# A change to a kernel

A Trainium2 kernel in Tile for eight cores. Each change is traced through the code before it is run; then its result is given, and at the end why.

## The inputs

From the reference program:

~~~python
kernel_name = 'mk_conv_seq_d1_conv_nchw512_r2_c1aab3'
_drawn_inputs = setup_float32
def setup_float32(seed: int=0):
    np.random.seed(seed)
    _w = jnp.asarray
    def _rec_inputs():
        import jax
        import jax.numpy as jnp
        _gk = jax.random.key(0)
        x = 7.22e-05 + 1 * jax.random.normal(jax.random.fold_in(_gk, 1), (4, 256, 32, 32), jnp.float32)
        return x
    x = _rec_inputs()
    def _L0_conv_setup():
        import jax, jax.numpy as jnp
        import numpy as np
        C = 256
        CQK = C // 8
        key = jax.random.key(0)
        ks = jax.random.split(key, 7)
        s = 0.02
        x = jax.random.normal(ks[0], (4, C, 32, 32), dtype=jnp.float32)
        Wq = jax.random.normal(ks[1], (CQK, C), dtype=jnp.float32) * s
        bq = jnp.zeros((CQK,), dtype=jnp.float32)
        Wk = jax.random.normal(ks[2], (CQK, C), dtype=jnp.float32) * s
        bk = jnp.zeros((CQK,), dtype=jnp.float32)
        Wv = jax.random.normal(ks[3], (C, C), dtype=jnp.float32) * s
        bv = jnp.zeros((C,), dtype=jnp.float32)
        return {'x': x, 'Wq': Wq, 'bq': bq, 'Wk': Wk, 'bk': bk, 'Wv': Wv, 'bv': bv}
    _L0_conv_all = _L0_conv_setup()
    _L0_conv_in = {k: v for k, v in _L0_conv_all.items() if k in ('Wq', 'bq', 'Wk', 'bk', 'Wv', 'bv')}
    del _L0_conv_all
    return {'x': x, 'L0_conv_Wq': _L0_conv_in['Wq'], 'L0_conv_bq': _L0_conv_in['bq'], 'L0_conv_Wk': _L0_conv_in['Wk'], 'L0_conv_bk': _L0_conv_in['bk'], 'L0_conv_Wv': _L0_conv_in['Wv'], 'L0_conv_bv': _L0_conv_in['bv']}
def setup_float32(seed=0):
    import zlib
    import numpy as np
    out = dict(_drawn_inputs(seed))
    spreads = {'L0_conv_bq': (0.0, 0.8), 'L0_conv_bk': (0.0, 0.8), 'L0_conv_bv': (0.0, 0.1)}
    factors = {'L0_conv_Wq': 4.268, 'L0_conv_Wk': 4.042, 'L0_conv_Wv': 3.241}
    for name, (base, spread) in spreads.items():
        noise = np.random.default_rng([zlib.crc32(name.encode()), seed]).standard_normal(out[name].shape)
        drawn = base * np.exp(spread * noise) if base else spread * noise
        out[name] = jnp.asarray(drawn.astype(out[name].dtype))
    for name, factor in factors.items():
        out[name] = (out[name] * factor).astype(out[name].dtype)
    return out
def setup_inputs():
    return {k: jnp.asarray(v).astype(jnp.bfloat16) for k, v in setup_float32(0).items()}
~~~

## The kernel

This version passes the check below.

~~~python
import concourse.bass as bass
from concourse import mybir
from concourse.libnrt import (
    PhysicalAddress,
    get_dma_mask_from_physical,
    logical_to_physical_core_id,
)
from concourse.masks import make_identity
P = 128
BF = mybir.dt.bfloat16
F32 = mybir.dt.float32
ACT = mybir.ActivationFunctionType
ALU = mybir.AluOpType
AX = mybir.AxisListType
ENG = mybir.EngineType
NT = 4
VW = 130
def input_shard_spec():
    return {
        "x": (("core_a", "core_b"), None, None, None),
        "L0_conv_Wv": ("hbm", None),
    }
def kernel(tc, ins, outs):
    nc = tc.nc
    x = ins["x"].rearrange("b (k p) h w -> p (b k) (h w)", p=P)
    out = outs[0].rearrange("b (k p) h w -> p (b k) (h w)", p=P).rearrange(
        "p a (t j) -> p a t j", t=NT
    )
    wq, wk, wv = ins["L0_conv_Wq"], ins["L0_conv_Wk"], ins["L0_conv_Wv"]
    bq, bk, bv = ins["L0_conv_bq"], ins["L0_conv_bk"], ins["L0_conv_bv"]
    def place(arm):
        rank = arm.logical % 8
        base = arm.logical - rank
        phys = [
            logical_to_physical_core_id(base + r, arm.node_id_4, trn_type="TRN2")
            for r in range(8)
        ]
        return rank, phys
    with (
        tc.sbuf_pool(name="sb", bufs=1) as sb,
        tc.sbuf_pool(name="wk", bufs=2) as wkp,
        tc.psum_pool(name="ps", bufs=1) as psp,
    ):
        x_sb = sb.tile([P, 2, 1024], BF, name="x_sb")
        wqk_sb = sb.tile([64, 256], BF, name="wqk_sb")
        wv_sb = sb.tile([P, 256], BF, name="wv_sb")
        bq_sb = sb.tile([32, 1], BF, name="bq_sb")
        bk_sb = sb.tile([P, 1], BF, name="bk_sb")
        bv_sb = sb.tile([P, 2], BF, name="bv_sb")
        bv32 = sb.tile([P, 2], F32, name="bv32")
        xb = sb.tile([P, 2, NT, P], F32, name="xb")
        own = [sb.tile([P, 2, 2, P], BF, name=f"own{i}") for i in range(NT)]
        recv = sb.tile([P, NT, 3, 2, 2, P], BF, name="recv")
        ident = sb.tile([P, P], BF, name="ident")
        warm = sb.tile([P, 512], BF, name="warm")
        wT = [sb.tile([P, P], BF, name=f"wT{k}") for k in range(2)]
        wvT = sb.tile([P, 2, P], BF, name="wvT")
        vT = sb.tile([P, 2, 8, VW], BF, name="vT")
        qd = sb.tile([P, NT, P], BF, name="qd")
        ka = sb.tile([P, 1024], BF, name="ka")
        junk = sb.tile([P, 512], BF, name="junk")
        with tc.collective(
            replica_groups=[list(range(8))],
            shared_outs=[recv[:], vT[:], *(t[:] for t in own)],
            sems=NT * 4 + 1,
        ) as cc:
            vsem = cc.sems[NT * 4]
            with tc.manual_schedule(
                engines={ENG.PE, ENG.Activation, ENG.DVE, ENG.SP, ENG.Pool}
            ):
                nc.sync.dma_start(out=x_sb[:, :, 0:512], in_=x[:, :, 0:512])
                nc.scalar.dma_start(out=wqk_sb[0:32, :], in_=wq[:, :])
                nc.sync.dma_start(out=wqk_sb[32:64, :], in_=wk[:, :])
                nc.sync.dma_start(out=x_sb[:, :, 512:1024], in_=x[:, :, 512:1024])
                nc.sync.dma_start(out=wv_sb[:], in_=wv[:, :])
                nc.vector.memset(warm[:], 0.0)
                nc.vector.memset(qd[0:96], 0.0)
                hv = nc.vector.partition_id() % 2
                ha = nc.scalar.partition_id() % 2
                tab = wkp.tile([P, 1], F32, name="tab")
                nc.scalar.activation(tab[:], warm[:, 0:1], ACT.Exp)
                make_identity(nc, ident[:])
                hg = nc.gpsimd.partition_id() % 2
                nc.gpsimd.dma_start(out=bk_sb[96:128, :], in_=bk[:].unsqueeze(1))
                nc.gpsimd.dma_start(out=bq_sb[:], in_=bq[:].unsqueeze(1))
                nc.gpsimd.dma_start(out=bv_sb[:], in_=bv[:].rearrange("(k p) -> p k", p=P))
                nc.gpsimd.memset(ka[0:96], -1.0)
                nc.gpsimd.memset(vT[:, 0, :, P:VW], 1.0)
                nc.gpsimd.tensor_copy(bv32[:], bv_sb[:])
                x_t = x_sb[:].rearrange("p k (t h i) -> p k t h i", t=NT, h=2)
                def residual(f, ch):
                    k = hg if ch == 0 else 1 - hg
                    nc.gpsimd.tensor_scalar(
                        xb[:, ch, 2 * f : 2 * f + 2, :],
                        x_t[:, bass.ds(k, 1), 2 * f : 2 * f + 2, bass.ds(hg, 1), :],
                        bv32[:, bass.ds(k, 1)],
                        None,
                        op0=ALU.add,
                    )
                def bank(i, shape, name, dt=F32):
                    return psp.tile(shape, dt, name=name, offset=2048 * i)
                pwm = bank(5, [P, 512], "pwm")
                for cols in (512, 512, 512, 512, 512, 256):
                    nc.tensor.matmul(
                        pwm[:, 0:cols], warm[:, 0:P], warm[:, 0:cols], start=True, stop=True
                    )
                pw = bank(1, [P, 2, 64], "pw", BF)
                for kc in range(2):
                    nc.tensor.transpose(
                        pw[:, kc, :], wqk_sb[:, kc * P : (kc + 1) * P], ident[0:64, 0:64]
                    )
                for kc in range(2):
                    nc.vector.tensor_copy(
                        wT[kc][:].rearrange("p (w g d) -> p w g d", w=2, g=2),
                        pw[:, kc, :]
                        .rearrange("p (w d) -> p w d", w=2)
                        .unsqueeze(2)
                        .to_broadcast([P, 2, 2, 32]),
                    )
                pqk = [bank(0, [P, 512], "pqk0"), bank(4, [P, 512], "pqk1")]
                def qk_mm(f):
                    for kc in range(2):
                        nc.tensor.matmul(
                            pqk[f][:],
                            wT[kc][:],
                            x_sb[:, kc, f * 512 : (f + 1) * 512],
                            start=kc == 0,
                            stop=kc == 1,
                        )
                def k_evac(f):
                    nc.scalar.activation(
                        ka[96:128, f * 512 : (f + 1) * 512],
                        pqk[f][96:128, :],
                        ACT.Identity,
                        bias=bk_sb[96:128, :],
                    )
                def q_cols(it, n, h):
                    f, t = it // 2, it % 2
                    src = pqk[f][0:32, :].rearrange("p (t h i) -> p t h i", t=2, h=2)[
                        :, t : t + n, bass.ds(h, 1), :
                    ]
                    return qd[96:128, it : it + n, :], src
                def s1_mm(it, h):
                    nc.tensor.matmul(
                        s1[it][:, h * 512 : (h + 1) * 512],
                        qd[:, it, :],
                        ka[:, h * 512 : (h + 1) * 512],
                        start=True,
                        stop=True,
                    )
                def v_proj(c):
                    pv = bank(6 + c, [P, 4, P], f"pv{c}")
                    for j in range(4):
                        jt = c * 4 + j
                        for kc in range(2):
                            nc.tensor.matmul(
                                pv[:, j, :],
                                x_sb[:, kc, jt * P : (jt + 1) * P],
                                wvT[:, kc, :],
                                start=kc == 0,
                                stop=kc == 1,
                            )
                    return pv
                def v_evac(c, pv):
                    nc.scalar.copy(vT[:, 0, c * 4 : (c + 1) * 4, 0:P], pv[:])
                row_max = {}
                s1, s2, e, acc, rec = {}, {}, {}, {}, {}
                def max_part(it, h):
                    src = s1[it][:, h * 512 : (h + 1) * 512]
                    if h == 0:
                        row_max[it] = wkp.tile([P, 2], F32, name="mh")
                        nc.vector.reduce_max(row_max[it][:, 0:1], src, axis=AX.X)
                    else:
                        nc.vector.tensor_scalar(
                            junk[:],
                            src,
                            row_max[it][:, 0:1],
                            None,
                            op0=ALU.max,
                            op1=ALU.max,
                            accum_out=row_max[it][:, 1:2],
                        )
                def full_max(it):
                    row_max[it] = wkp.tile([P, 2], F32, name="mh")
                    nc.vector.reduce_max(row_max[it][:, 1:2], s1[it][:], axis=AX.X)
                def make_diag(it):
                    m = row_max[it]
                    nc.vector.tensor_scalar(
                        qd[0:96, it, 0:96], ident[0:96, 0:96], m[0:96, 1:2], None, op0=ALU.mult
                    )
                    nc.vector.tensor_scalar(
                        qd[0:32, it, 96:128],
                        ident[96:128, 96:128],
                        m[96:128, 1:2],
                        None,
                        op0=ALU.mult,
                    )
                def sT_mm(it):
                    s2[it] = [bank(h, [P, 4, P], f"s2_{it}_{h}") for h in range(2)]
                    for jt in range(8):
                        nc.tensor.matmul(
                            s2[it][jt // 4][:, jt % 4, :],
                            ka[:, jt * P : (jt + 1) * P],
                            qd[:, it, :],
                            start=True,
                            stop=True,
                        )
                def exp(it, h):
                    if h == 0:
                        e[it] = wkp.tile([P, 8, P], BF, name="e")
                    nc.scalar.activation(e[it][:, h * 4 : (h + 1) * 4, :], s2[it][h][:], ACT.Exp)
                def av(it, ch):
                    if ch == 0:
                        acc[it] = [bank(2 + c, [P, 512], f"acc{it}_{c}") for c in range(2)]
                    n = P + 1 - ch
                    for jt in range(8):
                        nc.tensor.matmul(
                            acc[it][ch][:, 0:n],
                            e[it][:, jt, :],
                            vT[:, ch, jt, 0:n],
                            start=jt == 0,
                            stop=jt == 7,
                        )
                def recip(it):
                    rec[it] = wkp.tile([P, 1], F32, name="r")
                    nc.vector.reciprocal(rec[it][:], acc[it][0][:, P : P + 1])
                o = {}
                def scale(it, ch):
                    o[it, ch] = wkp.tile([P, P], BF, name=f"o{ch}")
                    nc.scalar.activation(
                        o[it, ch][:], acc[it][ch][:, 0:P], ACT.Copy, scale=rec[it][:]
                    )
                def pT(it, ch):
                    return acc[it][ch][:, 256:320].bitcast(BF)
                def out_t(it, ch):
                    nc.tensor.transpose(pT(it, ch), o[it, ch][:], ident[:])
                def finish(it, ch):
                    nc.vector.tensor_tensor(
                        own[it][:, ch, 0, :], pT(it, ch), xb[:, ch, it, :], op=ALU.add
                    )
                def add_bq(cols, eng):
                    dst, src = cols
                    if eng is nc.vector:
                        nc.vector.tensor_scalar(dst, src, bq_sb[:], None, op0=ALU.add)
                    else:
                        nc.scalar.activation(dst, src, ACT.Identity, bias=bq_sb[:])
                qk_mm(0)
                k_evac(0)
                pwv = bank(1, [P, 2, P], "pwv", BF)
                for kc in range(2):
                    nc.tensor.transpose(
                        pwv[:, kc, :], wv_sb[:, kc * P : (kc + 1) * P], ident[:]
                    )
                nc.vector.tensor_copy(wvT[:], pwv[:])
                qk_mm(1)
                add_bq(q_cols(0, 1, hv), nc.vector)
                add_bq(q_cols(1, 1, hv), nc.vector)
                k_evac(1)
                pv0 = v_proj(0)
                v_evac(0, pv0)
                s1[0] = bank(0, [P, 1024], "s1_0")
                s1_mm(0, 0)
                max_part(0, 0)
                residual(0, 0)
                residual(0, 1)
                pv1 = v_proj(1)
                add_bq(q_cols(2, 2, ha), nc.scalar)
                v_evac(1, pv1)
                s1_mm(0, 1)
                max_part(0, 1)
                s1[1] = bank(2, [P, 1024], "s1_1")
                s1_mm(1, 0)
                s1_mm(1, 1)
                s1[2] = bank(4, [P, 1024], "s1_2")
                s1_mm(2, 0)
                s1_mm(2, 1)
                for arm in tc.SwitchCoreId([ENG.Pool], n=256):
                    rank, phys = place(arm)
                    peer = rank ^ 1
                    pa = PhysicalAddress.from_phys(phys[peer])
                    mask = get_dma_mask_from_physical(phys[rank], phys[peer])
                    cc.remote_dma(
                        vT[:, 1].rearrange("p j c -> p (j c)"),
                        vT[:, 0].rearrange("p j c -> p (j c)"),
                        remote_sem=vsem,
                        pid=pa.pnc,
                        routing_id=pa.rid,
                        dma_engine_mask=mask,
                    )
                    cc.wait_inc(vsem, bin(mask).count("1"), acquire=[vT[:, 1]])
                residual(1, 0)
                residual(1, 1)
                make_diag(0)
                sT_mm(0)
                exp(0, 0)
                exp(0, 1)
                full_max(1)
                make_diag(1)
                s1[3] = bank(6, [P, 1024], "s1_3")
                s1_mm(3, 0)
                s1_mm(3, 1)
                av(0, 0)
                av(0, 1)
                sT_mm(1)
                max_part(2, 0)
                recip(0)
                scale(0, 0)
                scale(0, 1)
                exp(1, 0)
                exp(1, 1)
                max_part(2, 1)
                make_diag(2)
                out_t(0, 0)
                out_t(0, 1)
                finish(0, 0)
                finish(0, 1)
                sT_mm(2)
                av(1, 0)
                av(1, 1)
                max_part(3, 0)
                recip(1)
                scale(1, 0)
                scale(1, 1)
                exp(2, 0)
                exp(2, 1)
                max_part(3, 1)
                make_diag(3)
                out_t(1, 0)
                out_t(1, 1)
                finish(1, 0)
                finish(1, 1)
                sT_mm(3)
                av(2, 0)
                av(2, 1)
                recip(2)
                scale(2, 0)
                scale(2, 1)
                exp(3, 0)
                exp(3, 1)
                out_t(2, 0)
                out_t(2, 1)
                finish(2, 0)
                finish(2, 1)
                av(3, 0)
                av(3, 1)
                recip(3)
                scale(3, 0)
                scale(3, 1)
                out_t(3, 0)
                out_t(3, 1)
                finish(3, 0)
                finish(3, 1)
            for arm in tc.SwitchCoreId([ENG.Pool, ENG.SP], n=256):
                rank, phys = place(arm)
                masks = [get_dma_mask_from_physical(phys[r], phys[0]) for r in range(1, 8)]
                if rank == 0:
                    cc.wait_entry_barrier(synchronizes=[recv[:], *(t[:] for t in own)])
                    for it in range(NT):
                        for b in (0, 2, 1, 3):
                            src = own[it][:] if b == 0 else recv[:, it, b - 1]
                            n_in = 2 * sum(
                                bin(masks[r - 1]).count("1") for r in (2 * b, 2 * b + 1) if r
                            )
                            cc.wait_inc(cc.sems[it * 4 + b], n_in, acquire=[src])
                            nc.sync.dma_start(
                                out=out[:, 2 * b : 2 * b + 2, it],
                                in_=src.rearrange("p k h i -> p k (h i)"),
                            )
                else:
                    pa = PhysicalAddress.from_phys(phys[0])
                    for it in range(NT):
                        b, h = rank // 2, rank % 2
                        for ch in range(2):
                            k = ch ^ h
                            cc.remote_dma(
                                own[it][:, k, 1, :] if b == 0 else recv[:, it, b - 1, k, h, :],
                                own[it][:, ch, 0, :],
                                remote_sem=cc.sems[it * 4 + b],
                                pid=pa.pnc,
                                routing_id=pa.rid,
                                dma_engine_mask=masks[rank - 1],
                            )
~~~

## The check

Each version is built for the chip and then run in the instruction-level simulator with its race detector on. The run must end, and the outputs must be finite and agree with the reference within bounds. A version can fail by a data race, a semaphore race, a deadlock, NaN or inf, wrong values, a read of memory that it has not written, or a refusal by the build. The simulator fills memory that was never written with NaN and refuses most reads of bytes that still belong to an earlier tile. Tile gives a tile its slot at its first write; tiles of one tag take their slots in the order in which the code first writes them, while other ready work may be reordered; a deadlock over slots is found when the kernel is built.

## Change 1, to the kernel above

~~~diff
--- before.py
+++ after.py
@@ -79,11 +79,11 @@
                 ha = nc.scalar.partition_id() % 2
                 tab = wkp.tile([P, 1], F32, name="tab")
                 nc.scalar.activation(tab[:], warm[:, 0:1], ACT.Exp)
+                nc.gpsimd.dma_start(out=bk_sb[96:128, :], in_=bk[:].unsqueeze(1))
                 make_identity(nc, ident[:])
-                hg = nc.gpsimd.partition_id() % 2
-                nc.gpsimd.dma_start(out=bk_sb[96:128, :], in_=bk[:].unsqueeze(1))
                 nc.gpsimd.dma_start(out=bq_sb[:], in_=bq[:].unsqueeze(1))
                 nc.gpsimd.dma_start(out=bv_sb[:], in_=bv[:].rearrange("(k p) -> p k", p=P))
+                hg = nc.gpsimd.partition_id() % 2
                 nc.gpsimd.memset(ka[0:96], -1.0)
                 nc.gpsimd.memset(vT[:, 0, :, P:VW], 1.0)
                 nc.gpsimd.tensor_copy(bv32[:], bv_sb[:])
@@ -140,9 +140,13 @@
                         :, t : t + n, bass.ds(h, 1), :
                     ]
                     return qd[96:128, it : it + n, :], src
+                def s1_half(it, h):
+                    if isinstance(s1[it], list):
+                        return s1[it][h][:]
+                    return s1[it][:, h * 512 : (h + 1) * 512]
                 def s1_mm(it, h):
                     nc.tensor.matmul(
-                        s1[it][:, h * 512 : (h + 1) * 512],
+                        s1_half(it, h),
                         qd[:, it, :],
                         ka[:, h * 512 : (h + 1) * 512],
                         start=True,
@@ -166,7 +170,7 @@
                 row_max = {}
                 s1, s2, e, acc, rec = {}, {}, {}, {}, {}
                 def max_part(it, h):
-                    src = s1[it][:, h * 512 : (h + 1) * 512]
+                    src = s1_half(it, h)
                     if h == 0:
                         row_max[it] = wkp.tile([P, 2], F32, name="mh")
                         nc.vector.reduce_max(row_max[it][:, 0:1], src, axis=AX.X)
@@ -196,7 +200,7 @@
                         op0=ALU.mult,
                     )
                 def sT_mm(it):
-                    s2[it] = [bank(h, [P, 4, P], f"s2_{it}_{h}") for h in range(2)]
+                    s2[it] = [bank(h + (4 if it == 2 else 0), [P, 4, P], f"s2_{it}_{h}") for h in range(2)]
                     for jt in range(8):
                         nc.tensor.matmul(
                             s2[it][jt // 4][:, jt % 4, :],
@@ -211,7 +215,7 @@
                     nc.scalar.activation(e[it][:, h * 4 : (h + 1) * 4, :], s2[it][h][:], ACT.Exp)
                 def av(it, ch):
                     if ch == 0:
-                        acc[it] = [bank(2 + c, [P, 512], f"acc{it}_{c}") for c in range(2)]
+                        acc[it] = [bank((2, 2, 6, 4)[it] + c, [P, 512], f"acc{it}_{c}") for c in range(2)]
                     n = P + 1 - ch
                     for jt in range(8):
                         nc.tensor.matmul(
@@ -253,21 +257,21 @@
                     )
                 nc.vector.tensor_copy(wvT[:], pwv[:])
                 qk_mm(1)
-                add_bq(q_cols(0, 1, hv), nc.vector)
-                add_bq(q_cols(1, 1, hv), nc.vector)
+                add_bq(q_cols(0, 2, hv), nc.vector)
                 k_evac(1)
                 pv0 = v_proj(0)
                 v_evac(0, pv0)
-                s1[0] = bank(0, [P, 1024], "s1_0")
+                add_bq(q_cols(2, 2, ha), nc.scalar)
+                s1[0] = [bank(h, [P, 512], f"s1_0_{h}") for h in range(2)]
                 s1_mm(0, 0)
                 max_part(0, 0)
+                s1_mm(0, 1)
+                max_part(0, 1)
                 residual(0, 0)
                 residual(0, 1)
+                residual(1, 0)
                 pv1 = v_proj(1)
-                add_bq(q_cols(2, 2, ha), nc.scalar)
                 v_evac(1, pv1)
-                s1_mm(0, 1)
-                max_part(0, 1)
                 s1[1] = bank(2, [P, 1024], "s1_1")
                 s1_mm(1, 0)
                 s1_mm(1, 1)
@@ -288,7 +292,6 @@
                         dma_engine_mask=mask,
                     )
                     cc.wait_inc(vsem, bin(mask).count("1"), acquire=[vT[:, 1]])
-                residual(1, 0)
                 residual(1, 1)
                 make_diag(0)
                 sT_mm(0)
@@ -301,11 +304,11 @@
                 s1_mm(3, 1)
                 av(0, 0)
                 av(0, 1)
-                sT_mm(1)
                 max_part(2, 0)
                 recip(0)
                 scale(0, 0)
                 scale(0, 1)
+                sT_mm(1)
                 exp(1, 0)
                 exp(1, 1)
                 max_part(2, 1)
@@ -315,35 +318,35 @@
                 finish(0, 0)
                 finish(0, 1)
                 sT_mm(2)
+                exp(2, 0)
+                exp(2, 1)
                 av(1, 0)
                 av(1, 1)
                 max_part(3, 0)
                 recip(1)
                 scale(1, 0)
                 scale(1, 1)
-                exp(2, 0)
-                exp(2, 1)
                 max_part(3, 1)
                 make_diag(3)
+                sT_mm(3)
+                exp(3, 0)
+                exp(3, 1)
                 out_t(1, 0)
                 out_t(1, 1)
                 finish(1, 0)
                 finish(1, 1)
-                sT_mm(3)
                 av(2, 0)
                 av(2, 1)
                 recip(2)
                 scale(2, 0)
                 scale(2, 1)
-                exp(3, 0)
-                exp(3, 1)
+                av(3, 0)
+                av(3, 1)
                 out_t(2, 0)
                 out_t(2, 1)
+                recip(3)
                 finish(2, 0)
                 finish(2, 1)
-                av(3, 0)
-                av(3, 1)
-                recip(3)
                 scale(3, 0)
                 scale(3, 1)
                 out_t(3, 0)
~~~

### Trace

1. The diff, in order:
- Pool queue: the `bk_sb` DMA goes ahead of `make_identity`, and `hg` goes after the three bias DMAs.
- `s1_half` is added; `s1_mm` and `max_part` index through it.
- `sT_mm`: `s2[2]` moves from banks 0, 1 to banks 4, 5.
- `av`: `acc` starts at bank 2, 2, 6, 4 for `it` 0 to 3.
- Two one-tile vector q additions become `q_cols(0, 2, hv)`; the scalar one follows `v_evac(0, pv0)`.
- `s1[0]` becomes two tiles, in banks 0 and 1; its second half and maximum precede `v_proj(1)`.
- `residual(1, 0)` precedes the remote DMA.
- `sT_mm(1)` is listed after `scale(0, 1)`; `exp(2, *)` precedes `av(1, *)`; `sT_mm(3)` and `exp(3, *)` precede `out_t(1, *)`; `av(3, *)` precedes `out_t(2, *)`; `recip(3)` precedes `finish(2, *)`.

2. Pool prologue. Is `hg` used before it exists? Its first use is `residual(0, 0)`, reached in the trace after `hg = nc.gpsimd.partition_id() % 2`. `def residual` only captures the name. The DMA into `bk_sb[96:128, :]` touches nothing of `ident`. `bv32` is still copied after the `bv_sb` DMA.

3. `s1_half`. The dictionary `s1` is assigned after this function's definition but before the first call, so the closure resolves. For `it` 0 it returns `s1[0][h][:]`, shape [128, 512]; for 1 to 3 it returns the slice of a [128, 1024] tile. `full_max(1)` uses `s1[1][it]`-free indexing, `s1[it][:]`, with `it` = 1, a single tile. No list reaches it.

4. The merged q addition. `f, t = 0, 0`, n = 2: destination `qd[96:128, 0:2, :]`, source columns t 0:2 of `pqk[0][0:32]` with one dynamic h, so 256 elements on each side. Is the singleton h dimension a problem on VectorE? The former n = 1 call already gave that engine a source with the extra dimension, and the n = 2 element order (t, then i) matches the destination. PSUM is the only tensor input; `bq_sb[:]` is a per-partition scalar on partitions 0 to 31. VectorE may read PSUM and writes bf16 to SBUF, so the operands are legal. `k_evac(0)` reads partitions 96 to 127 of that bank on ScalarE: another quadrant, and the Trainium skill's PSUM page says different quadrants of one bank do not collide.

5. The two `s1[0]` tiles. Bank 0 held `pqk0`, whose last readers are `k_evac(0)` and the merged addition; both are listed before `s1_mm(0, 0)`. Bank 1 held `pw` and then `pwv`, last read by `tensor_copy(wvT[:], pwv[:])`, also earlier. `s1_mm(0, 1)` reads `ka[:, 512:1024]`: rows 96 to 127 come from `k_evac(1)`, rows 0 to 95 from the Pool memset, both listed earlier. `max_part(0, 0)` makes `row_max[0]` and part 1 completes it. While VectorE reads bank 0, TensorE writes bank 1, so no bank is shared.

6. The later scalar q addition. Does bank 4 get reused too early? `s1[2]` at banks 4 and 5 is first written after both `k_evac(1)` and this addition in program order, and bank 5's `pwm` is done with. Tile's tracking orders the reuse. `qd[:, 2:4]` has its rows 96 to 127 before `s1_mm(2, 0)`.

7. `s2[2]` in banks 4, 5. Previous tenant: `s1[2]`, read by `max_part(2, 0)` and `max_part(2, 1)`, both listed before `sT_mm(2)`. Each of the eight matmuls is its own group with `start=True, stop=True`; clearing the bank's bits cannot hurt, as no group is still accumulating. Readers are `exp(2, 0)` and `exp(2, 1)`. The next tenant is `acc[3]`, first written at `av(3, 0)`, after both. Banks 0, 1 go `s1_0_*`, `s2_0_*`, `s2_1_*`, `s2_3_*`; `exp(1, *)` precedes `sT_mm(3)`.

8. The new `acc` banks.
- `it` 0: banks 2, 3 after `full_max(1)` read `s1[1]`.
- `it` 1: banks 2, 3 after `finish(0, *)`, listed before `av(1, 0)`.
- `it` 2: banks 6, 7 after `s1[3]` was read by `max_part(3, 0)` and `(3, 1)`; earlier `pv0` and `pv1` were evacuated before `s1_mm(3, 0)`.
- `it` 3: banks 4, 5 as above.

Each tile is [128, 512] F32, 2048 bytes, one bank. Sums use columns 0 to 128 and `pT` uses 256 to 319, all written before being read. A transpose into the accumulator bank follows `scale`, which follows `recip`, so no reader on another engine is left there. Accumulation has already ended when the transpose clears bits.

9. Rotating slots, bufs=2. `e[2]` takes `e[0]`'s slot; its readers `av(0, *)` are earlier on TensorE. `e[3]` takes `e[1]`'s: `av(1, *)` precedes `sT_mm(3)`, hence `exp(3, 0)`. `mh`: `row_max[2]` follows `make_diag(0)`, `row_max[3]` follows `make_diag(1)`. `r`: `rec[2]` follows `scale(0, *)`, `rec[3]` follows `scale(1, *)`. `o0`/`o1`: `o[2]` follows `out_t(0)`, and `o[3]` at `scale(3)` follows `out_t(1)`. Every earlier tenant retires at an earlier listed instruction.

10. Can the new engine orders form a cycle? TensorE tail: sT1, out_t0, sT2, av1, sT3, out_t1, av2, av3, out_t2, out_t3. ScalarE: scale0, exp1, exp2, scale1, exp3, scale2, scale3. VectorE: max(2,0), recip0, max(2,1), diag2, finish0, max(3,0), recip1, max(3,1), diag3, finish1, recip2, recip3, finish2, finish3.
- `scale1` waits for `av1`, which needs `exp1` and `finish0`, both ahead.
- `sT3` waits for `diag3`, behind `recip1`, which needs only `av1`, ahead of `sT3`.
- `recip3` waits for `av3`, which needs `exp3` and not `finish2`.
- `out_t2` waits for `scale2`, which needs `recip2`, ahead of `recip3`.

All waits point backward in one listed order, so no cycle exists.

11. `residual(1, 0)` before the exchange. It reads `x_sb` (both halves loaded) and `bv32`, and writes `xb[:, 0, 2:4, :]`; `finish(2, 0)` and `finish(3, 0)` read that later. The exchange reads `vT[:, 0]`, untouched by it. `cc.wait_inc(vsem, ..., acquire=[vT[:, 1]])` remains before `av(0, 1)`. The final sends still follow every `finish`, and their semaphore counts are unaltered.

12. Values. `make_diag(it)` overwrites `qd` rows 0 to 95 only after all `s1_mm(it, *)` of that tile; the zero rows times -1 add nothing to the first scores, and the full maximum is subtracted afterward. Correction to step 3: the expression there is simply `s1[it][:]`.

13. No fault was found. The riskiest new access is `acc[3]` in banks 4, 5 just after `s2[2]`; it closes on `exp(2, 0)` and `exp(2, 1)`, listed well before `av(3, 0)`. The forecast is a pass, with residual doubt over unseen builder checks.

Verdict before the run: it passes the check (chance of passing: 91 in 100).

### Result

The version passed the check.

## Why change 1 passed

A near version deadlocked:

~~~text
concourse.bass_interp.DeadlockException: Deadlock detected!
Tile acc3_0_882 (needed by I-884, InstMatmult from kernel.py::221) is waiting for a slot of tag 'offset=4096 bytes=2048 bufs=1 align_bytes=32' of pool 'ps' (bufs=1); all of that tag's slots are held by acc2_0_858.
If the tiles on a line above must be live at the same time, raise bufs= for their tag or give some of them another tag.
If tiles on the same bytes must be live at the same time, give one of them other bytes, for example with offset= or a larger ring window.
Core 0, ins I-885, InstMatmult from kernel.py::221 deadlocked waiting for instruction I-884, InstMatmult from kernel.py::221 to start in instruction I-885
[cut]
~~~

From that version to this one:

~~~diff
--- before.py
+++ after.py
@@ -216,5 +216,5 @@
                 def av(it, ch):
                     if ch == 0:
-                        acc[it] = [bank(2 + c, [P, 512], f"acc{it}_{c}") for c in range(2)]
+                        acc[it] = [bank((2, 2, 6, 4)[it] + c, [P, 512], f"acc{it}_{c}") for c in range(2)]
                     n = P + 1 - ch
                     for jt in range(8):
~~~

The order now puts `av(3, 0)` and `av(3, 1)` before `out_t(2, 0)`, and `recip(3)` before `finish(2, 0)`. At `av(3, 0)`, `acc[2]` is therefore still live: `pT` is a view of its columns 256 to 319, which `out_t(2, ch)` writes and `finish(2, ch)` reads.

The line that keeps this right is `bank((2, 2, 6, 4)[it] + c, ...)`. It puts `acc[2]` in banks 6 and 7 and `acc[3]` in banks 4 and 5. The previous tenants there, `s2[2]`, are last read by `exp(2, *)`, ahead of `av(3, 0)`.

The near version had `bank(2 + c, ...)`, so each pair sat in banks 2 and 3. Its message names acc3_0_882 waiting for the tag at offset=4096 (2048 × 2), held by acc2_0_858. That slot frees only after `out_t(2, 0)` and `finish(2, 0)`. With the engine order fixed by `tc.manual_schedule`, `out_t(2, 0)` stands behind `av(3, 0)` on TensorE, so neither can go first.

Reuse of 2 and 3 by `acc[1]` is safe because `finish(0, *)` precedes `av(1, 0)`. The deciding rule, one live tile per offset slot, comes from the message; the order comes from the code. The near version gave no program, and no chip run of the passing one is shown.

The trace in hindsight. The forecast was right. Steps 8 and 10 decided it: step 8 gives `acc[2]` banks 6, 7 and `acc[3]` banks 4, 5, and step 10 notes that `av3` needs `exp3` "and not `finish2`", which holds only because those banks differ. The trace closed on `exp(2, *)`, the last readers of the earlier tenant `s2[2]`, and never said aloud that `acc[2]` outlives `av(3, 0)`.

Recounted: the three engine orders in step 10, the 256 elements in step 4, 2048 bytes per accumulator. The garbled indexing in step 3 is mended in step 12. The doubt over unseen builder checks in step 13 is settled for the build; no step rested on left-out lines.

To carry over. When a reorder starts the next tile's accumulation before the previous tile's last use, check every view of the old PSUM tile, such as a transpose parked in its spare columns, and confirm that the new tile has other banks whose tenants finish earlier.
